# A change to a kernel

A Trainium2 kernel in Tile for eight cores. Each change is traced through the code before it is run; then its result is given, and at the end why.

## The inputs

From the reference program:

~~~python
kernel_name = 'mk_xattn_seq_d1_seqx_r2_e61799'
~~~

The reference program's inputs, by name, type and shape, before any split over the cores:

~~~text
x: bfloat16 [2, 2048, 576]
ctx_1152: bfloat16 [2, 128, 576]
L0_xattn_Wq: bfloat16 [576, 576]
L0_xattn_Wk: bfloat16 [576, 576]
L0_xattn_Wv: bfloat16 [576, 576]
L0_xattn_Wo: bfloat16 [576, 576]
L0_xattn_Wk_vip: bfloat16 [576, 576]
L0_xattn_Wv_vip: bfloat16 [576, 576]
L0_xattn_Wo_vip: bfloat16 [576, 576]
~~~

## The kernel

This version passes the check below.

~~~python
import numpy as np
import ml_dtypes
from concourse import bass, mybir
from concourse.libnrt import PhysicalAddress, get_dma_mask_from_physical, logical_to_physical_core_id
BF = mybir.dt.bfloat16
F32 = mybir.dt.float32
ALU = mybir.AluOpType
ACT = mybir.ActivationFunctionType
AX = mybir.AxisListType
ENG = mybir.EngineType
SHIFT = 60.0
LIMIT = 120.0
TS = [0, 128, 256, 384, 448]
SZ = [128, 128, 128, 128, 128]
def input_shard_spec():
    quad = ("core_b", "hbm")
    return {
        "x": ("core_a", quad, None),
        "ctx_1152": ("core_a", None, None),
        "L0_xattn_Wk": (quad, None),
        "L0_xattn_Wv": (quad, None),
        "L0_xattn_Wk_vip": (quad, None),
        "L0_xattn_Wv_vip": (quad, None),
        "L0_xattn_Wo_vip": (None, quad),
    }
def phys_of(arm, rank):
    lg = arm.logical - arm.logical % 8 + rank
    return PhysicalAddress.from_phys(logical_to_physical_core_id(lg, arm.node_id_4, trn_type="TRN2"))
def head_slot(h):
    if h < 12:
        return h // 3, h % 3
    return 4 + (h - 12) // 2, (h - 12) % 2
def kernel(tc, ins, outs):
    nc = tc.nc
    x, ctx = ins["x"], ins["ctx_1152"]
    wsl = [ins["L0_xattn_" + n] for n in ("Wk", "Wv", "Wk_vip", "Wv_vip")]
    wq, wo, wov = ins["L0_xattn_Wq"], ins["L0_xattn_Wo"], ins["L0_xattn_Wo_vip"]
    out = outs[0]
    NT = 4
    bf = ml_dtypes.bfloat16
    cst = np.zeros((128, 464), np.float32)
    cst[:, 0:128] = np.eye(128)
    vc = np.zeros((128, 4, 48), np.float32)
    vc[:120, :, 36] = 1
    vc[120:, :, 37] = 1
    for k in range(8):
        vc[120 + k, :, 38 + k] = 1
    cst[:, 128:320] = vc.reshape(128, 192)
    cst[:120, 320] = 1
    cst[:36, 321] = 1
    cst[36:72, 322] = 1
    cst[:, 323] = 1
    for h in range(16):
        j, i = head_slot(h)
        cst[36 * i:36 * i + 36, 324 + 16 * j + h] = 1
    c_cst = nc.inline_tensor(cst.astype(bf), name="c_cst")
    ind = np.zeros((6, 6, 3, 128), np.float32)
    for i in range(3):
        ind[2 * i, :, i, :120] = 1
        ind[2 * i + 1, :, i, 120:] = 1
    c_ind = nc.inline_tensor(ind.astype(bf), name="c_ind")
    with tc.sbuf_pool(name="sb", bufs=1) as sb, tc.sbuf_pool(name="wk", bufs=2) as wk, \
            tc.psum_pool(name="ps", bufs=6) as ps, tc.psum_pool(name="ps2", bufs=1) as ps2:
        cst_sb = sb.tile([128, 464], BF, name="cst_sb")
        ident = cst_sb[:, 0:128]
        mask = sb.tile([128, 3], F32, name="mask")
        w_sb = sb.tile([72, 4, 2, 576], BF, name="w_sb")
        wo_sb = sb.tile([96, 6, 576], BF, name="wo_sb")
        wov_sb = sb.tile([96, 6, 144], BF, name="wov_sb")
        x_all = sb.tile([128, NT, 576], BF, name="x_all")
        warm = sb.tile([128, 512], BF, name="warm")
        ctx_sb = sb.tile([128, 576], BF, name="ctx_sb")
        wq_sb = sb.tile([96, 6, 576], BF, name="wq_sb")
        ctxT = sb.tile([128, 5, 128], BF, name="ctxT")
        wT = sb.tile([128, 5, 4, 144], BF, name="wT")
        wovT = sb.tile([72, 2, 576], BF, name="wovT")
        kT = sb.tile([72, 2, 128], BF, name="kT")
        v_src = sb.tile([128, 4, 48], BF, name="v_src")
        vvbd = sb.tile([72, 2, 128], BF, name="vvbd")
        vo_src = sb.tile([32, 576], BF, name="vo_src")
        K_bd = sb.tile([128, 6, 384], BF, name="K_bd")
        V_aug = sb.tile([128, 16, 48], BF, name="V_aug")
        VO = sb.tile([128, 576], BF, name="VO")
        wqT = sb.tile([128, 5, 576], BF, name="wqT")
        woT = sb.tile([128, 5, 576], BF, name="woT")
        xT = [sb.tile([128, 5, 256], BF, name=f"xT{h}") for h in range(2)]
        qT = [sb.tile([128, 2, 6, 128], BF, name=f"qT{h}") for h in range(2)]
        m_pad = sb.tile([128, 6, 128], BF, name="m_pad")
        every = [sb.tile([128, 8, 576], BF, name=f"every{i}") for i in range(NT)]
        xf = x[0]
        nc.vector.memset(warm[:], 0.0)
        nc.vector.memset(K_bd[:], 0.0)
        def load_w(n, eng):
            eng.dma_start(out=w_sb[:, n], in_=wsl[n].rearrange("(g p) d -> p g d", g=2))
        def load_x(h, eng):
            eng.dma_start(out=x_all[:, 2 * h:2 * h + 2, :], in_=xf[256 * h:256 * h + 256].rearrange("(i p) d -> p i d", p=128))
        nc.sync.dma_start(out=cst_sb[:], in_=c_cst[:])
        nc.scalar.dma_start(out=ctx_sb[:], in_=ctx[0])
        load_w(0, nc.sync)
        load_w(2, nc.scalar)
        load_w(1, nc.sync)
        load_w(3, nc.scalar)
        nc.sync.dma_start(out=wq_sb[:], in_=wq.rearrange("(a p) d -> p a d", p=96))
        load_x(0, nc.sync)
        load_x(1, nc.sync)
        nc.sync.dma_start(out=K_bd[108:114, :, :], in_=c_ind[:].rearrange("p j i k -> p j (i k)"))
        for h in range(2):
            nc.vector.memset(qT[h][64:128], 0.0)
        nc.vector.memset(ctxT[0:64, 4], 0.0)
        nc.vector.memset(wqT[0:64, 4], 0.0)
        nc.gpsimd.memset(vvbd[:], 0.0)
        nc.gpsimd.memset(woT[0:64, 4], 0.0)
        nc.gpsimd.tensor_copy(mask[:], cst_sb[:, 320:323])
        nc.gpsimd.tensor_copy(v_src[:].rearrange("p h d -> p (h d)"), cst_sb[:, 128:320])
        qsq = [sb.tile([128, 6, 256], BF, name=f"qsq{h}") for h in range(2)]
        ksq = sb.tile([72, 2, 128], BF, name="ksq")
        bias = sb.tile([128, 1], F32, name="bias")
        nc.gpsimd.memset(bias[:], -SHIFT)
        dummy = sb.tile([1, 1], F32, name="dummy")
        nc.vector.memset(dummy[:], 0.0)
        nc.scalar.activation(dummy[:], dummy[:], ACT.Exp)
        cnt = [0]
        def evac(dst, src):
            cnt[0] += 1
            if cnt[0] % 2:
                nc.vector.tensor_copy(dst, src)
            else:
                nc.scalar.copy(dst, src)
        alt = [0]
        def bank(shape, dt):
            alt[0] += 1
            return ps.tile(shape, dt, tag="t", name="bank")
        def q_one(h, j):
            e0 = 108 * j if j < 4 else 432 + 72 * (j - 4)
            ne = 108 if j < 4 else 72
            qp = ps.tile([128, 2, 128], F32, tag="t", name="qp")
            for t in range(5):
                nc.tensor.matmul(qp[0:ne], wqT[:, t, e0:e0 + ne], xT[h][:, t, :], start=t == 0, stop=t == 4)
            nc.scalar.copy(qT[h][0:ne, :, j, :], qp[0:ne])
        def q_sq(h, j):
            ne = 108 if j < 4 else 72
            nc.vector.tensor_tensor(qsq[h][0:ne, j, :].rearrange("p (i r) -> p i r", i=2), qT[h][0:ne, :, j, :], qT[h][0:ne, :, j, :], ALU.mult)
        def q_norm(h, qn):
            for i in range(2):
                for j in range(6):
                    ne = 108 if j < 4 else 72
                    nc.tensor.matmul(qn[:, i, :], qsq[h][0:ne, j, 128 * i:128 * i + 128], cst_sb[0:ne, 324 + 16 * j:340 + 16 * j],
                                     start=j == 0, stop=j == 5)
        def s_pair(i, jj):
            q = qT[i // 2][:, i % 2]
            mp = m_pad[:, :, 108:114].rearrange("p j (i t) -> p t j i", t=2)
            j0 = 2 * jj
            nb = 3 if j0 < 4 else 2
            nk = 36 * nb
            s = ps2.tile([128, 2, 512], F32, tag="s", name="s")
            for u in range(2):
                nc.tensor.matmul(s[:, u, 0:128 * nb], q[0:nk, j0 + u, :], K_bd[0:nk, j0 + u, 0:128 * nb], start=True, stop=True)
            sv = s[:, :, 0:128 * nb].rearrange("p j (i k) -> p j i k", k=128)
            nc.vector.tensor_reduce(mp[:, 0, j0:j0 + 2, 0:nb], sv[:, :, :, 0:120], AX.X, ALU.max, negate=True)
            nc.vector.tensor_reduce(mp[:, 1, j0:j0 + 2, 0:nb], sv[:, :, :, 120:128], AX.X, ALU.max, negate=True)
        def m_move(i):
            mt = ps.tile([128, 6, 128], BF, tag="t", name="mt")
            for j in range(6):
                nc.tensor.transpose(mt[:, j, :], m_pad[:, j, :], ident)
            q = qT[i // 2][96:128, i % 2]
            nc.vector.tensor_tensor(q, q, mt[96:128], ALU.add)
        def probs(i, g):
            q = qT[i // 2][:, i % 2]
            st = ps.tile([128, 4, 128], F32, tag="t", name="st")
            for u in range(4):
                j, b = head_slot(4 * g + u)
                nc.tensor.matmul(st[:, u, :], K_bd[0:114, j, 128 * b:128 * b + 128], q[0:114, j, :], start=True, stop=True)
            nc.scalar.activation(pT[i][:, 4 * g:4 * g + 4, :], st[:], ACT.Exp, bias=bias[:], scale=1.0 / 6.0)
        def pv_norm(i):
            oq = oqs[i]
            pv = ps2.tile([128, 2, 512], F32, tag="s", name="pv")
            pvv = pv[:, :, 0:368].rearrange("p g (h d) -> p g h d", h=8)
            for h in range(16):
                nc.tensor.matmul(pvv[:, h // 8, h % 8, :], pT[i][:, h, :], V_aug[:, h, 0:46], start=True, stop=True)
            r = wk.tile([128, 2, 8, 2], F32, name="r")
            nc.vector.reciprocal(r[:], pvv[:, :, :, 36:38])
            nc.vector.tensor_tensor(oq[:, 0:576].rearrange("p (g h d) -> p g h d", g=2, h=8), pvv[:, :, :, 0:36],
                                    r[:, :, :, 0:1].to_broadcast([128, 2, 8, 36]), ALU.mult)
            nc.vector.tensor_tensor(oq[:, 576:704].rearrange("p (g h d) -> p g h d", g=2, h=8), pvv[:, :, :, 38:46],
                                    r[:, :, :, 1:2].to_broadcast([128, 2, 8, 8]), ALU.mult)
        def o_trans(i):
            ot = ps.tile([128, 6, 128], BF, tag="t", name="ot")
            for t in range(6):
                c0 = TS[t] if t < 5 else 576
                nc.tensor.transpose(ot[:, t, :], oqs[i][:, c0:c0 + 128], ident)
            return ot
        def o_proj(i, n):
            op = ps.tile([128, 288], F32, tag="t", name="op")
            cs = slice(288 * n, 288 * n + 288)
            for t in range(6):
                rhs = woT[:, t, cs] if t < 5 else VO[:, cs]
                nc.tensor.matmul(op[:], oTs[i][:, t, :], rhs, start=t == 0, stop=t == 5)
            return op
        def o_add(i, n, op):
            cs = slice(288 * n, 288 * n + 288)
            nc.vector.tensor_tensor(every[i][:, 0, cs], op[:], x_all[:, i, cs], ALU.add)
        pT = [wk.tile([128, 16, 128], BF, name="pT") for i in range(NT)]
        oqs = [wk.tile([128, 704], BF, name="oq") for i in range(NT)]
        oTs = [wk.tile([128, 6, 128], BF, name="oT") for i in range(NT)]
        def keep_warm(n):
            wp = ps.tile([128, 512], F32, tag="t", name="wp")
            for k in range(n):
                nc.tensor.matmul(wp[:], warm[:, 0:128], warm[:], start=True, stop=True)
        def x_trans(i):
            pt = ps.tile([128, 5, 128], BF, tag="t", name="xt")
            for t in range(5):
                nc.tensor.transpose(pt[:, t, :], x_all[:, i, TS[t]:TS[t] + 128], ident)
            (nc.vector.tensor_copy if i % 2 else nc.scalar.copy)(xT[i // 2][:, :, 128 * (i % 2):128 * (i % 2) + 128], pt[:])
        def sq_trans(dst, src, t):
            wt = ps.tile([128, 6, 96], BF, tag="t", name="wt")
            for a in range(6):
                nc.tensor.transpose(wt[:, a, :], src[:, a, TS[t]:TS[t] + 128], ident[0:96, 0:96])
            p0 = 64 if t == 4 else 0
            (nc.scalar.copy if t % 2 else nc.vector.tensor_copy)(dst[p0:128, t], wt[p0:128].rearrange("p a e -> p (a e)"))
        def wo_trans(t):
            sq_trans(woT, wo_sb, t)
        def w_trans(n):
            pt = ps.tile([128, 5, 144], BF, tag="t", name="pt")
            for t in range(5):
                for g in range(2):
                    nc.tensor.transpose(pt[:, t, 72 * g:72 * g + 72], w_sb[:, n, g, TS[t]:TS[t] + 128], ident[0:72, 0:72])
            evac(wT[:, 0:3, n], pt[:, 0:3])
            evac(wT[:, 3:5, n], pt[:, 3:5])
        def wov_trans():
            for g in range(2):
                pt = ps.tile([72, 576], BF, tag="t", name="pt")
                for a in range(6):
                    nc.tensor.transpose(pt[:, 96 * a:96 * a + 96], wov_sb[:, a, 72 * g:72 * g + 72], ident[0:96, 0:96])
                nc.vector.tensor_copy(wovT[:, g], pt[:])
        def vo_mult():
            for n in range(2):
                vop = ps.tile([128, 288], F32, tag="t", name="vop")
                for g in range(2):
                    nc.tensor.matmul(vop[:], vvbd[:, g, :], wovT[:, g, 288 * n:288 * n + 288], start=g == 0, stop=g == 1)
                nc.scalar.copy(vo_src[:, 288 * n:288 * n + 288], vop[0:32, :])
        with tc.manual_schedule(engines={ENG.PE, ENG.DVE, ENG.Activation}):
            keep_warm(7)
            pt = ps.tile([128, 5, 128], BF, tag="t", name="ct")
            for t in range(5):
                nc.tensor.transpose(pt[:, t, :], ctx_sb[:, TS[t]:TS[t] + 128], ident)
            nc.vector.tensor_copy(ctxT[:, 0:4], pt[:, 0:4])
            nc.scalar.copy(ctxT[64:128, 4], pt[64:128, 4])
            w_trans(0)
            w_trans(2)
            w_trans(1)
            w_trans(3)
            kp = ps.tile([72, 2, 128], F32, tag="t", name="kp")
            for g in range(2):
                for t in range(5):
                    nc.tensor.matmul(kp[:, g, 0:120], wT[:, t, 0, 72 * g:72 * g + 72], ctxT[:, t, 0:120], start=t == 0, stop=t == 4)
                for t in range(5):
                    nc.tensor.matmul(kp[:, g, 120:128], wT[:, t, 2, 72 * g:72 * g + 72], ctxT[:, t, 120:128], start=t == 0, stop=t == 4)
            ksum = wk.tile([72, 2, 2, 1], F32, name="ksum")
            groups = [slice(0, 120), slice(120, 128)]
            for a, gs in enumerate(groups):
                nc.vector.tensor_reduce(ksum[:, :, a, :], kp[:, :, gs], AX.X, ALU.add)
            for a, gs in enumerate(groups):
                n = gs.stop - gs.start
                nc.vector.scalar_tensor_tensor(kT[:, :, gs], ksum[:, :, a, :].to_broadcast([72, 2, n]), -1.0 / n, kp[:, :, gs], ALU.mult, ALU.add)
            nc.vector.tensor_tensor(ksq[:], kT[:], kT[:], ALU.mult)
            vp = ps.tile([128, 144], F32, tag="t", name="vp")
            for t in range(5):
                nc.tensor.matmul(vp[:], ctxT[:, t, :], wT[:, t, 1, :], start=t == 0, stop=t == 4)
            nc.vector.tensor_scalar(v_src[:, :, 0:36], vp[:].rearrange("p (h d) -> p h d", h=4), mask[:, 0:1], None, ALU.mult)
            vvp = ps.tile([72, 2, 8], F32, tag="t", name="vvp")
            for g in range(2):
                for t in range(5):
                    nc.tensor.matmul(vvp[:, g, :], wT[:, t, 3, 72 * g:72 * g + 72], ctxT[:, t, 120:128], start=t == 0, stop=t == 4)
            for hh in range(2):
                for g in range(2):
                    c0 = 16 * g + 8 * hh
                    nc.vector.tensor_scalar(vvbd[:, g, c0:c0 + 8], vvp[:, g, :], mask[0:72, 1 + hh:2 + hh], None, ALU.mult)
            keep_warm(2)
            sq_trans(wqT, wq_sb, 0)
            sq_trans(wqT, wq_sb, 1)
            kn = ps.tile([128, 4, 128], F32, tag="t", name="kn")
            for h in range(4):
                nc.tensor.matmul(kn[:, h, :], cst_sb[0:72, 321 + h % 2:322 + h % 2].to_broadcast([72, 128]), ksq[:, h // 2, :], start=True, stop=True)
            nc.vector.tensor_reduce(v_src[:, :, 46:47], kn[:], AX.X, ALU.max)
            x_trans(0)
            sq_trans(wqT, wq_sb, 2)
            x_trans(1)
            sq_trans(wqT, wq_sb, 3)
            sq_trans(wqT, wq_sb, 4)
            for j in range(3):
                q_one(0, j)
            x_trans(2)
            x_trans(3)
            with tc.collective(replica_groups=[list(range(8))], shared_outs=[K_bd[:], V_aug[:]], sems=2) as cc:
                for arm in tc.SwitchCoreId([ENG.Pool], n=256):
                    c = arm.logical % 8
                    me = phys_of(arm, c)
                    tr = []
                    for o in range(4):
                        dst = phys_of(arm, c - c % 4 + (c + o) % 4)
                        cl = c % 4
                        to = dict(rid=dst.rid, pnc=dst.pnc)
                        pieces = []
                        for hh in range(4):
                            j, i = head_slot(4 * cl + hh)
                            pieces.append(([bass.Src(kT[36 * (hh % 2):36 * (hh % 2) + 36, hh // 2, :])],
                                           [bass.Dst(K_bd[36 * i:36 * i + 36, j, 128 * i:128 * i + 128], write_sem=cc.sems[0].sem, **to)]))
                        pieces.append(([bass.Src(v_src[:].rearrange("p h d -> p (h d)"))],
                                       [bass.Dst(V_aug[:, 4 * cl:4 * cl + 4, :].rearrange("p h d -> p (h d)"), write_sem=cc.sems[1].sem, **to)]))
                        tr.append(bass.RemoteDMATransfer(dma_engine_mask=0x1111 << o, pieces=pieces))
                    cc.remote_dma_fused(tr)
                cc.wait_inc(cc.sems[0], 16, acquire=[K_bd[:]])
                cc.wait_inc(cc.sems[1], 16, acquire=[V_aug[:]])
            nc.scalar.copy(wov_sb[0:1, 0, 0:1], K_bd[0:1, 0, 0:1])
            nc.sync.dma_start(out=wov_sb[:], in_=wov.rearrange("(a p) d -> p a d", p=96))
            nc.scalar.copy(wo_sb[0:1, 0, 0:1], K_bd[0:1, 0, 0:1])
            nc.sync.dma_start(out=wo_sb[:], in_=wo.rearrange("(a p) d -> p a d", p=96))
            for j in range(3, 6):
                q_one(0, j)
            for j in range(6):
                q_sq(0, j)
            def bound(h):
                qn = ps.tile([128, 2, 16], F32, tag="t", name="qn")
                q_norm(h, qn)
                big = wk.tile([128, 1], F32, name="big")
                qmx = wk.tile([128, 16], F32, name="qmx")
                over = wk.tile([128, 1], BF, name="over")
                nc.vector.tensor_reduce(qmx[:].rearrange("p (h o) -> p h o", o=1), qn[:].rearrange("p i h -> p h i"), AX.X, ALU.max)
                nc.vector.tensor_tensor(qmx[:], qmx[:], V_aug[:, :, 46], ALU.mult)
                nc.vector.tensor_reduce(big[:], qmx[:], AX.X, ALU.max)
                nc.vector.tensor_scalar(over[:], big[:], (6.0 * LIMIT) ** 2, None, ALU.is_gt)
                return over
            def count(over):
                flag = wk.tile([1, 1], mybir.dt.int32, name="flag")
                fp = ps.tile([1, 1], F32, tag="t", name="fp")
                nc.tensor.matmul(fp[:], over[:], cst_sb[:, 323:324], start=True, stop=True)
                nc.vector.tensor_copy(flag[:], fp[:])
                return flag
            def guard(h, flag):
                unsafe = nc.values_load(flag[:], engines=(ENG.PE, ENG.DVE, ENG.Activation), min_val=0, max_val=128)
                with tc.If(unsafe > 0):
                    nc.vector.memset(m_pad[:], 0.0)
                    for i in (2 * h, 2 * h + 1):
                        for jj in range(3):
                            s_pair(i, jj)
                        m_move(i)
            def o_move(i):
                nc.vector.tensor_copy(oTs[i][:], o_trans(i)[:])
            def o_half(i, n):
                o_add(i, n, o_proj(i, n))
            q_one(1, 0)
            over = bound(0)
            q_one(1, 1)
            q_one(1, 2)
            flag = count(over)
            q_one(1, 3)
            guard(0, flag)
            parts = [(i, 0, 576) for i in range(NT - 2)] + [(i, c, c + 288) for i in (NT - 2, NT - 1) for c in (0, 288)]
            with tc.collective(replica_groups=[list(range(8))], shared_outs=[VO[:]] + [e[:] for e in every], sems=1 + len(parts), stream="out") as cc:
                for g in range(4):
                    probs(0, g)
                wov_trans()
                wo_trans(0)
                vo_mult()
                for arm in tc.SwitchCoreId([ENG.Pool], n=256):
                    c = arm.logical % 8
                    tr = []
                    for o in range(4):
                        dst = phys_of(arm, c - c % 4 + (c + o) % 4)
                        cl = c % 4
                        tr.append(bass.RemoteDMATransfer(dma_engine_mask=0x1111 << o, pieces=[
                            ([bass.Src(vo_src[:])], [bass.Dst(VO[32 * cl:32 * cl + 32, :], rid=dst.rid, pnc=dst.pnc, write_sem=cc.sems[0].sem)])]))
                    cc.remote_dma_fused(tr)
                cc.wait_inc(cc.sems[0], 16, acquire=[VO[:]])
                pv_norm(0)
                wo_trans(1)
                wo_trans(2)
                for g in range(4):
                    probs(1, g)
                wo_trans(3)
                wo_trans(4)
                q_one(1, 4)
                q_one(1, 5)
                o_move(0)
                for j in range(6):
                    q_sq(1, j)
                o_half(0, 0)
                over = bound(1)
                pv_norm(1)
                flag = count(over)
                o_half(0, 1)
                guard(1, flag)
                for g in range(4):
                    probs(2, g)
                o_move(1)
                probs(3, 0)
                probs(3, 1)
                o_half(1, 0)
                pv_norm(2)
                probs(3, 2)
                probs(3, 3)
                o_half(1, 1)
                o_move(2)
                pv_norm(3)
                o_half(2, 0)
                o_half(2, 1)
                ot = o_trans(3)
                nc.vector.tensor_copy(oTs[3][:, 0:3], ot[:, 0:3])
                nc.scalar.copy(oTs[3][:, 3:6], ot[:, 3:6])
                o_half(3, 0)
                o_half(3, 1)
                for arm in tc.SwitchCoreId([ENG.Pool, ENG.SP], n=256):
                    r = arm.logical % 8
                    dst = phys_of(arm, 0)
                    me = phys_of(arm, r)
                    if r == 0:
                        cc.wait_entry_barrier(synchronizes=[e[:, 1:8] for e in every])
                        n = sum(bin(get_dma_mask_from_physical(phys_of(arm, rr).phys, dst.phys)).count("1") for rr in range(1, 8))
                        for k, (i, c0, c1) in enumerate(parts):
                            cc.wait_inc(cc.sems[1 + k], n, acquire=[every[i][:, 1:8, c0:c1]])
                            nc.sync.dma_start(out=out.rearrange("b (r i p) d -> i p (b r) d", r=4, i=NT, p=128)[i][:, :, c0:c1], in_=every[i][:, :, c0:c1])
                    else:
                        em = get_dma_mask_from_physical(me.phys, dst.phys)
                        for k, (i, c0, c1) in enumerate(parts):
                            cc.remote_dma(every[i][:, r, c0:c1], every[i][:, 0, c0:c1], remote_sem=cc.sems[1 + k], pid=dst.pnc,
                                          routing_id=dst.rid, dma_engine_mask=em)
~~~

## The check

Each version is built for the chip and then run in the instruction-level simulator with its race detector on. The run must end, and the outputs must be finite and agree with the reference within bounds. A version can fail by a data race, a semaphore race, a deadlock, NaN or inf, wrong values, a read of memory that it has not written, or a refusal by the build. The simulator fills memory that was never written with NaN and refuses most reads of bytes that still belong to an earlier tile. Tile gives a tile its slot at its first write; tiles of one tag take their slots in the order in which the code first writes them, while other ready work may be reordered; a deadlock over slots is found when the kernel is built.

## Change 1, to the kernel above

~~~diff
--- before.py
+++ after.py
@@ -113,6 +113,11 @@
         nc.gpsimd.tensor_copy(mask[:], cst_sb[:, 320:323])
         nc.gpsimd.tensor_copy(v_src[:].rearrange("p h d -> p (h d)"), cst_sb[:, 128:320])
         qsq = [sb.tile([128, 6, 256], BF, name=f"qsq{h}") for h in range(2)]
+        km_src = sb.tile([128, 4], F32, name="km_src")
+        km = sb.tile([128, 16], F32, name="km")
+        flag_src = sb.tile([1, 16], F32, name="flag_src")
+        flags = sb.tile([1, 8, 16], F32, name="flags")
+        nc.gpsimd.memset(flag_src[:], 0.0)
         ksq = sb.tile([72, 2, 128], BF, name="ksq")
         bias = sb.tile([128, 1], F32, name="bias")
         nc.gpsimd.memset(bias[:], -SHIFT)
@@ -278,15 +283,15 @@
             keep_warm(2)
             sq_trans(wqT, wq_sb, 0)
             sq_trans(wqT, wq_sb, 1)
-            kn = ps.tile([128, 4, 128], F32, tag="t", name="kn")
-            for h in range(4):
-                nc.tensor.matmul(kn[:, h, :], cst_sb[0:72, 321 + h % 2:322 + h % 2].to_broadcast([72, 128]), ksq[:, h // 2, :], start=True, stop=True)
-            nc.vector.tensor_reduce(v_src[:, :, 46:47], kn[:], AX.X, ALU.max)
             x_trans(0)
             sq_trans(wqT, wq_sb, 2)
             x_trans(1)
             sq_trans(wqT, wq_sb, 3)
             sq_trans(wqT, wq_sb, 4)
+            kn = ps.tile([128, 4, 128], F32, tag="t", name="kn")
+            for h in range(4):
+                nc.tensor.matmul(kn[:, h, :], cst_sb[0:72, 321 + h % 2:322 + h % 2].to_broadcast([72, 128]), ksq[:, h // 2, :], start=True, stop=True)
+            nc.vector.tensor_reduce(km_src[:].rearrange("p (h o) -> p h o", o=1), kn[:], AX.X, ALU.max)
             for j in range(3):
                 q_one(0, j)
             x_trans(2)
@@ -319,48 +324,55 @@
                 q_one(0, j)
             for j in range(6):
                 q_sq(0, j)
-            def bound(h):
-                qn = ps.tile([128, 2, 16], F32, tag="t", name="qn")
-                q_norm(h, qn)
+            def bound():
+                qn = ps.tile([128, 4, 16], F32, tag="t", name="qn")
+                q_norm(0, qn)
+                q_norm(1, qn)
+                return qn
+            def over_limit(qn):
                 big = wk.tile([128, 1], F32, name="big")
                 qmx = wk.tile([128, 16], F32, name="qmx")
                 over = wk.tile([128, 1], BF, name="over")
                 nc.vector.tensor_reduce(qmx[:].rearrange("p (h o) -> p h o", o=1), qn[:].rearrange("p i h -> p h i"), AX.X, ALU.max)
-                nc.vector.tensor_tensor(qmx[:], qmx[:], V_aug[:, :, 46], ALU.mult)
+                nc.vector.tensor_tensor(qmx[:], qmx[:], km[:], ALU.mult)
                 nc.vector.tensor_reduce(big[:], qmx[:], AX.X, ALU.max)
                 nc.vector.tensor_scalar(over[:], big[:], (6.0 * LIMIT) ** 2, None, ALU.is_gt)
                 return over
             def count(over):
-                flag = wk.tile([1, 1], mybir.dt.int32, name="flag")
                 fp = ps.tile([1, 1], F32, tag="t", name="fp")
                 nc.tensor.matmul(fp[:], over[:], cst_sb[:, 323:324], start=True, stop=True)
-                nc.vector.tensor_copy(flag[:], fp[:])
-                return flag
-            def guard(h, flag):
-                unsafe = nc.values_load(flag[:], engines=(ENG.PE, ENG.DVE, ENG.Activation), min_val=0, max_val=128)
-                with tc.If(unsafe > 0):
-                    nc.vector.memset(m_pad[:], 0.0)
-                    for i in (2 * h, 2 * h + 1):
-                        for jj in range(3):
-                            s_pair(i, jj)
-                        m_move(i)
+                nc.vector.tensor_copy(flag_src[:, 0:1], fp[:])
             def o_move(i):
                 nc.vector.tensor_copy(oTs[i][:], o_trans(i)[:])
             def o_half(i, n):
                 o_add(i, n, o_proj(i, n))
-            q_one(1, 0)
-            over = bound(0)
-            q_one(1, 1)
-            q_one(1, 2)
-            flag = count(over)
-            q_one(1, 3)
-            guard(0, flag)
+            def probs4(i):
+                for g in range(4):
+                    probs(i, g)
+            def gather(cc, parts, first):
+                for arm in tc.SwitchCoreId([ENG.Pool, ENG.SP], n=256):
+                    r = arm.logical % 8
+                    dst = phys_of(arm, 0)
+                    me = phys_of(arm, r)
+                    if r == 0:
+                        cc.wait_entry_barrier(synchronizes=[e[:, 1:8] for e in every])
+                        n = sum(bin(get_dma_mask_from_physical(phys_of(arm, rr).phys, dst.phys)).count("1") for rr in range(1, 8))
+                        for k, (i, c0, c1) in enumerate(parts):
+                            cc.wait_inc(cc.sems[first + k], n, acquire=[every[i][:, 1:8, c0:c1]])
+                            nc.sync.dma_start(out=out.rearrange("b (r i p) d -> i p (b r) d", r=4, i=NT, p=128)[i][:, :, c0:c1], in_=every[i][:, :, c0:c1])
+                    else:
+                        em = get_dma_mask_from_physical(me.phys, dst.phys)
+                        for k, (i, c0, c1) in enumerate(parts):
+                            cc.remote_dma(every[i][:, r, c0:c1], every[i][:, 0, c0:c1], remote_sem=cc.sems[first + k], pid=dst.pnc,
+                                          routing_id=dst.rid, dma_engine_mask=em)
             parts = [(i, 0, 576) for i in range(NT - 2)] + [(i, c, c + 288) for i in (NT - 2, NT - 1) for c in (0, 288)]
-            with tc.collective(replica_groups=[list(range(8))], shared_outs=[VO[:]] + [e[:] for e in every], sems=1 + len(parts), stream="out") as cc:
-                for g in range(4):
-                    probs(0, g)
+            with tc.collective(replica_groups=[list(range(8))], shared_outs=[VO[:], km[:], flags[:]] + [e[:] for e in every],
+                               sems=2 + len(parts), stream="out") as cc:
+                probs4(0)
+                q_one(1, 0)
+                q_one(1, 1)
                 wov_trans()
-                wo_trans(0)
+                q_one(1, 2)
                 vo_mult()
                 for arm in tc.SwitchCoreId([ENG.Pool], n=256):
                     c = arm.logical % 8
@@ -368,38 +380,38 @@
                     for o in range(4):
                         dst = phys_of(arm, c - c % 4 + (c + o) % 4)
                         cl = c % 4
+                        to = dict(rid=dst.rid, pnc=dst.pnc, write_sem=cc.sems[0].sem)
                         tr.append(bass.RemoteDMATransfer(dma_engine_mask=0x1111 << o, pieces=[
-                            ([bass.Src(vo_src[:])], [bass.Dst(VO[32 * cl:32 * cl + 32, :], rid=dst.rid, pnc=dst.pnc, write_sem=cc.sems[0].sem)])]))
+                            ([bass.Src(vo_src[:])], [bass.Dst(VO[32 * cl:32 * cl + 32, :], **to)]),
+                            ([bass.Src(km_src[:])], [bass.Dst(km[:, 4 * cl:4 * cl + 4], **to)])]))
                     cc.remote_dma_fused(tr)
-                cc.wait_inc(cc.sems[0], 16, acquire=[VO[:]])
+                cc.wait_inc(cc.sems[0], 16, acquire=[VO[:], km[:]])
                 pv_norm(0)
+                probs4(1)
+                wo_trans(0)
+                wo_trans(2)
+                o_move(0)
                 wo_trans(1)
-                wo_trans(2)
-                for g in range(4):
-                    probs(1, g)
                 wo_trans(3)
                 wo_trans(4)
-                q_one(1, 4)
-                q_one(1, 5)
-                o_move(0)
+                pv_norm(1)
+                for j in range(3, 6):
+                    q_one(1, j)
                 for j in range(6):
                     q_sq(1, j)
                 o_half(0, 0)
-                over = bound(1)
-                pv_norm(1)
-                flag = count(over)
+                probs4(2)
                 o_half(0, 1)
-                guard(1, flag)
-                for g in range(4):
-                    probs(2, g)
                 o_move(1)
-                probs(3, 0)
-                probs(3, 1)
+                qn = bound()
+                pv_norm(2)
+                over = over_limit(qn)
                 o_half(1, 0)
-                pv_norm(2)
-                probs(3, 2)
-                probs(3, 3)
+                probs4(3)
+                count(over)
                 o_half(1, 1)
+                cc.remote_dma_broadcast_einops(flags[:], flag_src[:], remote_sem=cc.sems[1], repeat="R p f -> S p R f")
+                cc.wait_inc(cc.sems[1], 16, acquire=[flags[:]])
                 o_move(2)
                 pv_norm(3)
                 o_half(2, 0)
@@ -409,18 +421,26 @@
                 nc.scalar.copy(oTs[3][:, 3:6], ot[:, 3:6])
                 o_half(3, 0)
                 o_half(3, 1)
-                for arm in tc.SwitchCoreId([ENG.Pool, ENG.SP], n=256):
-                    r = arm.logical % 8
-                    dst = phys_of(arm, 0)
-                    me = phys_of(arm, r)
-                    if r == 0:
-                        cc.wait_entry_barrier(synchronizes=[e[:, 1:8] for e in every])
-                        n = sum(bin(get_dma_mask_from_physical(phys_of(arm, rr).phys, dst.phys)).count("1") for rr in range(1, 8))
-                        for k, (i, c0, c1) in enumerate(parts):
-                            cc.wait_inc(cc.sems[1 + k], n, acquire=[every[i][:, 1:8, c0:c1]])
-                            nc.sync.dma_start(out=out.rearrange("b (r i p) d -> i p (b r) d", r=4, i=NT, p=128)[i][:, :, c0:c1], in_=every[i][:, :, c0:c1])
-                    else:
-                        em = get_dma_mask_from_physical(me.phys, dst.phys)
-                        for k, (i, c0, c1) in enumerate(parts):
-                            cc.remote_dma(every[i][:, r, c0:c1], every[i][:, 0, c0:c1], remote_sem=cc.sems[1 + k], pid=dst.pnc,
-                                          routing_id=dst.rid, dma_engine_mask=em)
+                gather(cc, parts, 2)
+            total = sb.tile([1, 1], F32, name="total")
+            flag = sb.tile([1, 1], mybir.dt.int32, name="flag")
+            nc.vector.tensor_reduce(total[:], flags[:, :, 0], AX.X, ALU.add)
+            nc.vector.tensor_copy(flag[:], total[:])
+            unsafe = nc.values_load(flag[:], min_val=0, max_val=1024)
+            with tc.If(unsafe > 0):
+                for i in range(NT):
+                    nc.vector.memset(m_pad[:], 0.0)
+                    for jj in range(3):
+                        s_pair(i, jj)
+                    m_move(i)
+                    pT[i] = wk.tile([128, 16, 128], BF, name="pT")
+                    oqs[i] = wk.tile([128, 704], BF, name="oq")
+                    oTs[i] = wk.tile([128, 6, 128], BF, name="oT")
+                    probs4(i)
+                    pv_norm(i)
+                    o_move(i)
+                    o_half(i, 0)
+                    o_half(i, 1)
+                whole = [(i, 0, 576) for i in range(NT)]
+                with tc.collective(replica_groups=[list(range(8))], shared_outs=[e[:] for e in every], sems=NT, stream="again") as cc:
+                    gather(cc, whole, 0)
~~~

### Trace

1. Hunks in order.
 - Setup: adds `km_src` [128,4], `km` [128,16], `flag_src` [1,16] and `flags` [1,8,16], all F32 in SBUF, with a Pool memset of `flag_src`.
 - Key norms: `kn` moves after the last `sq_trans(wqT, ...)`; its max goes to `km_src` instead of `v_src[:, :, 46:47]`.
 - Bound: `bound()` makes one `qn` [128,4,16] in tag "t" and calls `q_norm` twice. `over_limit` reads it and multiplies by `km`. `count` writes `flag_src[:, 0:1]`. `guard` goes and `gather` is factored out.
 - Collective "out": `km` and `flags` are added, sems become 2+6 = 8, and the `q_one`, `wo_trans`, `probs` and `pv_norm` calls are reordered.
 - VO transfer: a second piece carries `km_src` on `cc.sems[0]`.
 - Flags: a broadcast on `cc.sems[1]`, waited at 16.
 - Tail: `gather(cc, parts, 2)`, the sum of flags, one `If` that recomputes every tile, and a collective "again".

2. New SBUF bytes per partition: `km_src` 16, `km` 64, `flag_src` 64, `flags` 512, `total` and `flag` 4 each, before padding. This growth is small.

3. `kn`: [128,4,128] F32 is 2048 bytes, exactly one bank. `ksq` is written by the DVE multiply before it, and `cst_sb` by the first load. The reduce over [128,4,128] gives [128,4], which the rearranged `km_src` view [128,4,1] fits. Does anything still need `v_src[..., 46]`? `pv_norm` takes `V_aug[:, h, 0:46]`, so column 46 is no longer used as a norm; it is still initialised by the Pool copy of `cst_sb[:, 128:320]`, which fills all 48 columns. Closed by that copy.

4. `km`: who writes it before `over_limit` reads it? Each of four cores in the group sends `km_src` to `km[:, 4 * cl:4 * cl + 4]`; cl = 0 covers 0:4, cl = 1 covers 4:8, cl = 3 covers 12:16. All sixteen columns are covered. Head numbering 4·cl+hh agrees with column h of `qn`. Masks `0x1111 << o` have four bits each, so four senders give 16 on `sems[0]`. The first collective already puts four pieces of one transfer on `cc.sems[0].sem` and waits for 16, so a second piece on the semaphore does not by itself raise the count. `acquire=[VO[:], km[:]]` orders the read.

5. `qn`: which columns get written? The declaration is `qn = ps.tile([128, 4, 16], F32, tag="t", name="qn")`, 4·16·4 = 256 bytes per partition. The calls are `q_norm(0, qn)` and `q_norm(1, qn)`. The diff has no hunk over `q_norm`: after the hunk at old line 113 the next is at old line 278, and the definition stands between them. Its body remains `for i in range(2):` with output `qn[:, i, :]`.

6. By hand. `q_norm(0, qn)`: i = 0, j = 0..5 writes `qn[:, 0, :]`, bytes 0–63, start at j = 0, stop at j = 5; i = 1 writes `qn[:, 1, :]`, bytes 64–127. `q_norm(1, qn)`: h selects only the source `qsq[1]`; i = 0 again writes bytes 0–63 and i = 1 again bytes 64–127. Each j = 0 has `start`, so the second call overwrites the first rather than adding. Final coverage is bytes 0–127. Bytes 128–255, which are `qn[:, 2:4, :]`, have no writer anywhere.

7. Does the reader stay within 0:2? `over_limit` does `nc.vector.tensor_reduce(qmx..., qn[:].rearrange("p i h -> p h i"), AX.X, ALU.max)`. `qn[:]` is the whole tile, so i runs 0..3: for h = 0 it reads floats 0, 16, 32, 48; for h = 15, floats 15, 31, 47, 63. Floats 32–63 are the unwritten half. The reduce is outside any `If`, so every core executes it.

8. What lies in those bytes? Tag "t" has six slots, each padded to a bank. Before `qn`, many tiles have passed through all six: `wp` and `kn` fill 2048 bytes, `qp` 1024, the `xt` tiles 5·128·2 = 1280, `st` 2048. `qn` is given a slot at its first matmul, and bytes 128–255 of it are left from an earlier tile. Could the `start` flag zero them? The Trainium skill's PSUM page says `first_mm` clears bits over the zero region and not the data; unwritten bytes keep old contents. So the read takes bytes that still belong to another tile, which the simulator refuses. Were a slot somehow fresh, it would be NaN memory never written, the same class of fault.

9. Could something stop the run before that reduce? Slots for tag "pT" (two): `probs4(0)` and `probs4(1)` take both; `probs4(2)` follows `pv_norm(0)`, which frees the first; `probs4(3)` follows `pv_norm(1)`. "oq": `pv_norm(2)` follows `o_move(0)`; `pv_norm(3)` follows `o_move(1)`. "oT": `o_move(2)` follows `o_half(0, 1)`; the `oTs[3]` copies follow `o_half(1, 1)`. Tag "t": between `bound()` and `over_limit(qn)` only `pv_norm(2)` intervenes, and it uses `ps2`. No slot cycle is visible.

10. Sources of the moved calls: `q_one(1, 0..2)` needs `xT[1]`, written by `x_trans(2)` and `x_trans(3)`. `probs4(2)` follows `q_one(1, 3..5)`. `o_half(0, 0)` follows all five `wo_trans` calls and the VO wait. `q_sq(1, j)` precedes `bound()`. These all hold.

11. Semaphores: `parts` has 2+4 = 6 entries, so `first + k` runs 2..7 of eight. How the broadcast counts to 16 on `sems[1]` is in helper code left out, as is whether a collective may stand inside `tc.If`; neither is guessed at.

12. The recompute: `pT[i] = wk.tile(...)` makes new tiles, so nothing reuses a released one. `o_half` there rewrites `every[i][:, 0]` after the sends read it, on a taken branch.

13. Weighing: step 7 is certain on every schedule, on every core, and precedes the flag sum and the `If`. The loss of half 0's norms is a further value fault behind it. The forecast is that the max-reduce over `qn[:]` reads `qn[:, 2:4, :]`, never written and still holding another tile's data, and the run is refused there.

Verdict before the run: it reads memory that it has not written, or goes out of bounds (chance of passing: 3 in 100).

### Result

The version read memory that it had not written, or went out of bounds.

~~~text
concourse.bass_interp.WorkerFailure: Worker process crashed during simulation: 1 (exit code 1), 2 (exit code 1), 3 (exit code 1), 4 (exit code 1), 5 (exit code 1), 6 (exit code 1), 7 (exit code 1), 8 (exit code 1)
Worker 1 raised RuntimeError: Attempt to read data for psum tensor qn_1210 (id: 60) accessed memory that's potentially conflicting with
- st_1170 (line 174, id: 54)
(The other workers' errors are in this exception's `raised`, and on stderr.)
~~~

## Trying a fix

Steps 5 to 8 found this: the message's `qn_1210` is the four-row tile, and `st_1170` is the earlier tag "t" tile whose bytes remain under rows 2 and 3. The repair places `q_norm(1, qn)` in those rows, which also keeps half 0's norms.

~~~diff
--- before.py
+++ after.py
@@ -150,5 +150,5 @@
                 for j in range(6):
                     ne = 108 if j < 4 else 72
-                    nc.tensor.matmul(qn[:, i, :], qsq[h][0:ne, j, 128 * i:128 * i + 128], cst_sb[0:ne, 324 + 16 * j:340 + 16 * j],
+                    nc.tensor.matmul(qn[:, 2 * h + i, :], qsq[h][0:ne, j, 128 * i:128 * i + 128], cst_sb[0:ne, 324 + 16 * j:340 + 16 * j],
                                      start=j == 0, stop=j == 5)
         def s_pair(i, jj):
~~~

With h and i both in 0..1, `2 * h + i` covers rows 0 to 3, so the reduce reads only written floats. Each six-matmul group ends before the next start, so the shared bank is safe, and no space or count changes. The remaining risk is what the first fault hid: the flags broadcast, the load of `unsafe` and the collective inside `If`, whose helper code is not printed. Their counts agree, so a pass is likely. Chance of passing: 85 in 100.

The patched version passed the check.

The run confirms that the index cures the fault, with the whole change kept and no order added. It was not run on a chip, and the result does not show whether the `If` branch was taken. The same rows would be reached if `bound()` passed `qn[:, 0:2, :]` and `qn[:, 2:4, :]` to the two calls, with `q_norm` left as it is; that form was not run.

## Why change 1 failed

The rule that refuses such a read is the simulator's, stated in the check. Before the change `qn` was [128, 2, 16] with a tile for each `h`, so `qn[:, i, :]` covered it all.

The fault would reach a chip too: old scores would enter the maximum, while the norms of `qsq[0]` are lost, and the overflow test could then answer wrongly.

The trace in hindsight. The forecast was right, and steps 5 to 8 decided it. The result settles the doubt in step 8: the bytes belonged to an earlier tile. The loss of the first half's norms, named in step 13, does not occur in the patched version. Step 11 left the broadcast's count and the collective inside `tc.If` to lines not printed. This `repeat=` broadcast is a push in which each sender adds 2 to every receiver's `remote_sem`, 16 from eight cores, which matches the wait. The patched version keeps the broadcast, its wait and the collective inside `tc.If` unchanged, so none of them is refused by the build. The failing run stopped before it reached the branch.

To carry over. When a change widens a tile and calls an existing helper once per part, check that the helper's output index depends on the part, and compare the written columns with those that the reader takes from the whole tile.
